# A change to a kernel

A Trainium2 kernel in raw Bass. Each change is traced through the code before it is run; then its result is given, and at the end why.

## The inputs

From the reference program:

~~~python
kernel_name = 'mk_adaln_d1_jaxref_r4_8db7de'
~~~

The reference program's inputs, by name, type and shape:

~~~text
L0_attn_in_features: float32 [8, 512, 256]
L0_attn_q_proj_weight: float32 [256, 256]
L0_attn_k_proj_weight: float32 [256, 256]
L0_attn_v_proj_weight: float32 [256, 256]
L0_attn_o_proj_weight: float32 [256, 256]
L0_ffn_ln_g: float32 [256]
L0_ffn_ln_b: float32 [256]
L0_ffn_wq: float32 [256, 256]
L0_ffn_wk: float32 [256, 256]
L0_ffn_wv: float32 [256, 256]
L0_ffn_wo: float32 [256, 256]
L0_ffn_gate_w: float32 [8, 256]
L0_ffn_w1: float32 [8, 256, 1024]
L0_ffn_b1: float32 [8, 1024]
L0_ffn_w2: float32 [8, 1024, 256]
L0_ffn_b2: float32 [8, 256]
L0_c: float32 [8, 256]
L0_wmod: float32 [256, 1536]
~~~

## The kernel

This version passes the check below. Parts that the changes do not touch are left out, as marked.

~~~python
from contextlib import ExitStack
import numpy as np
import concourse.bass as bass
from concourse import mybir
F32 = mybir.dt.float32
BF16 = mybir.dt.bfloat16
I32 = mybir.dt.int32
ALU = mybir.AluOpType
ACT = mybir.ActivationFunctionType
AX_X = mybir.AxisListType.X
P = 128
LN_EPS = 1e-5
GATE_MIN = 0.25
NEWTON = 3
ROOT_STEPS = 3 + 3 * NEWTON
MASKED = -1e30
LEAD = 8
HEADS = (16, 32)
WIDTH = (16, 8)
CAUSAL = (True, False)
M_PARTS = 3
SLICES = 8
FIRST_SLICES = ((0, 4, 6), (0, 3, 5))
Q_COPIES = ((0, 3, False), (0, 2, False), (0, 1, False))
K_COPIES = ((0, 3, True), (1, 2, True), (2, 1, True))
BLANK_SLICES = ((3, 7), (6, 7))
TILES = (1, 2)
TILE_ROWS = (128, 64)
MAX_ROW = 61
ONES_DMAS = 18
UNIT_HEADS = 8
GROUP = 4
BATCHES = 8
LOOPS = BATCHES - 2
UNITS = ((0, 1), (2, 3, 4, 5))
T_STEPS = 4
VALUES_SLOT = 3
ROWS_AFTER = 2
ROWS_SLOT = 1
NORMALISE_SLOT = 2
LN_PIECES = 5 + ROOT_STEPS
def tile_of(a, k):
    return k * TILES[a] // GROUP
def column_of(a, g, k):
    per = GROUP // TILES[a]
    return g % (UNIT_HEADS // GROUP) * per + k % per
def turned(k):
    return (k + GROUP // 2) % GROUP
PIECES = {"qk": 2, "v": 2, "attention_out": 2, "ffn_sum": 2, "expert_in": 2, "expert_out": 8}
SLOTS = GROUP
def in_pieces(*item):
    return [(*item, part) for part in range(PIECES[item[0]])]
def attention(main, lead, beside, handed=(), hand_on=None):
    out, waiting = [], {at: [item] for at, item in handed}
    count = max(len(main), len(lead))
    early = set()
    for p in range(count):
        for k in range(SLOTS):
            if p < len(lead) and k not in early:
                out.append(("maxima", *lead[p], k))
            early.discard(k)
            if p < len(main):
                off, a, s = main[p]
                out.append(("scores", off, a, s, k))
            out += waiting.pop((p, k), [])
            for item in beside.pop(p * SLOTS + k, []):
                if item[0] == "maxima_early":
                    if p + 1 < len(lead):
                        early.add(item[1])
                        out.append(("maxima", *lead[p + 1], item[1]))
                elif item[0] == "values_early":
                    early.add("values")
                    out.append(("values", *main[p]))
                else:
                    out.append(item)
        if p < len(main) and "values" in early:
            early.discard("values")
        elif p < len(main):
            waiting.setdefault((p + 1, VALUES_SLOT), []).append(("values", *main[p]))
        if p < len(main):
            if s % T_STEPS == T_STEPS - 1:
                waiting.setdefault((p + 3, NORMALISE_SLOT), []).append(("normalise", off, a, s // T_STEPS))
        if p < len(lead) and lead[p][2] % GROUP == GROUP - 1:
            waiting.setdefault((p + ROWS_AFTER, ROWS_SLOT), []).append(("max_rows", lead[p][0], lead[p][1], lead[p][2] // GROUP))
    for p, k in sorted(waiting):
        if hand_on is None:
            out += waiting[p, k]
        else:
            hand_on += [((p - count, k), (i[0], i[1] - 1, *i[2:])) for i in waiting[p, k]]
    for slot in sorted(beside):
        assert slot >= count * SLOTS
        out += [item for item in beside[slot] if not item[0].endswith("_early")]
    return out
def place(plan, at, items, every=1):
    for n, item in enumerate(items):
        plan.setdefault(at + n * every, []).append(item)
def place_pieces(plan, ats, items):
    for at, item in zip(ats, items, strict=True):
        place(plan, at, in_pieces(*item))
def steps_of_attention(off, a):
    return [(off, a, s) for s in range(T_STEPS * HEADS[a] // GROUP)]
def layernorm_items(off, n):
    return [("layernorm", off, n, piece) for piece in range(LN_PIECES)]
def place_layernorm(plan, at, off, n, together=1):
    for piece, item in enumerate(layernorm_items(off, n)):
        place(plan, at + piece // together, [item])
def features_items(off, n):
    return [("to_features", off, n, c) for c in range(2)]
def v_items(a, off):
    return [("v", off, a, half) for half in range(2)]
def qk_items(a, off):
    return [("qk", off, a, t, oc) for t in range(2) for oc in range(2)]
def out_items(off):
    return [("attention_out", off, half) for half in range(2)]
def place_experts(plan, off, at):
    place(plan, at, [("head_features", off, 1, 0), ("head_features", off, 1, 1)], 2)
    place_pieces(plan, (at + 4, at + 8), [("ffn_sum", off, 0), ("ffn_sum", off, 1)])
    place(plan, at + 10, [("keep_x", off + 1)])
    for j, start in ((0, at + 12), (1, at + 12 + 4 * SLOTS)):
        place_pieces(plan, (start + 1, start + 2), [("expert_in", off, j, n) for n in range(2)])
        plan[start + 3] += [("gelu", off, j, n) for n in range(2)]
        plan[start + 3] += [("maxima_early", 0), ("maxima_early", 1), ("values_early",), ("maxima_early", 2), ("maxima_early", 3)]
        for n in range(2, 4):
            plan[start + 3] += [*in_pieces("expert_in", off, j, n), ("gelu", off, j, n)]
        if j == 0:
            plan[start + 3].append(("load_expert_in", off, 1))
        place(plan, start + 5, in_pieces("expert_out", off, j)[:2])
        place(plan, start + 9, in_pieces("expert_out", off, j)[2:])
        if j == 0:
            plan[start + 14].append(("load_expert_out", off, 1))
def sections():
    start = [("load_x", 0), *layernorm_items(0, 0)]
    before = [("load_mod", 0), *features_items(0, 0), ("load_x", 1)]
    for item in v_items(0, 0) + qk_items(0, 0):
        before += in_pieces(*item)
    before += [("stacks", 0, 0), ("stacks", 0, 1), *layernorm_items(1, 0), *features_items(1, 0),
               ("load_residual", 0), ("load_gate", 0)]
    ahead = steps_of_attention(0, 0) + steps_of_attention(1, 0)
    before += attention([], ahead[:LEAD], {})
    beside = {}
    place_pieces(beside, (1, 5, 9, 13), qk_items(0, 1))
    place(beside, 18, [("stacks", 1, 0)])
    place(beside, 36, [("stacks", 1, 1)])
    for item in v_items(0, 1):
        beside.setdefault(67, []).extend(in_pieces(*item))
    place(beside, 76, [("head_features", 0, 0, 0), ("head_features", 0, 0, 1)])
    place_pieces(beside, (78, 80), out_items(0))
    place(beside, 82, [("load_residual", 1)])
    place_layernorm(beside, 82, 0, 1, 4)
    place(beside, 87, [("ffn_input", 0, 0), ("ffn_input", 0, 1), ("load_mod", 1)])
    place(beside, 93, features_items(0, 1))
    place_layernorm(beside, 90, 0, 2, 4)
    place(beside, 96, features_items(0, 2))
    place_pieces(beside, (98, 100), v_items(1, 0))
    place_pieces(beside, (103, 106, 109, 112), qk_items(1, 0))
    place(beside, 114, [("stacks", 0, 2), ("stacks", 0, 3), ("keep_v", 0), ("keep_x", 0)])
    first = []
    before += attention(steps_of_attention(0, 0) + steps_of_attention(1, 0), ahead[LEAD:], beside, hand_on=first)
    before += attention([], steps_of_attention(0, 1)[:LEAD], {}, hand_on=first)
    first = sorted((at, (i[0], i[1] + 1, *i[2:])) for at, i in first)
    n1 = SLOTS * T_STEPS * HEADS[1] // GROUP
    beside = {}
    place(beside, 0, [("load_x", 2), ("load_expert_in", 0, 0), ("load_expert_out", 0, 0), ("stacks", 0, 4)])
    place(beside, 2, [("bias_part", 0, 0), ("bias_columns", 0)])
    place(beside, 12, [("head_features", 1, 0, 0), ("head_features", 1, 0, 1)], 2)
    place_layernorm(beside, 12, 2, 0)
    place_pieces(beside, (22, 27), out_items(1))
    place(beside, 28, [("load_residual", 2)])
    place(beside, 30, features_items(2, 0), 2)
    place_pieces(beside, (34, 37), v_items(0, 2))
    place(beside, 35, [("stacks", 0, 5)])
    place_pieces(beside, (40, 44, 48, 52), qk_items(0, 2))
    place(beside, 32, layernorm_items(1, 1), 2)
    place(beside, 66, [("ffn_input", 1, 0), ("ffn_input", 1, 1), ("load_mod", 2)])
    place(beside, 78, features_items(1, 1), 2)
    place_layernorm(beside, 76, 1, 2)
    place(beside, 71, [("stacks", 2, 0)])
    place(beside, 96, features_items(1, 2), 2)
    place_pieces(beside, (100, 104), v_items(1, 1))
    place(beside, 103, [("stacks", 2, 1)])
    place_pieces(beside, (108, 112, 117, 121), qk_items(1, 1))
    place(beside, n1 + 7, [("stacks", 1, 2), ("keep_v", 1)])
    place(beside, n1 + 35, [("stacks", 1, 3)])
    place_experts(beside, 0, n1 + 12)
    place(beside, n1 + 64, [("load_gate", 1)])
    ahead = steps_of_attention(0, 1)[LEAD:] + steps_of_attention(2, 0) + steps_of_attention(1, 1)[:LEAD]
    left = []
    loop = attention(steps_of_attention(0, 1) + steps_of_attention(2, 0), ahead, beside, first, left)
    assert first == sorted(left)
    beside = {}
    place(beside, 0, [("stacks", 0, 4), ("load_expert_in", 0, 0), ("load_expert_out", 0, 0)])
    place(beside, 2, [("bias_part", 0, 0), ("bias_columns", 0)])
    place(beside, 12, [("head_features", 1, 0, 0), ("head_features", 1, 0, 1)], 2)
    place_pieces(beside, (15, 18), out_items(1))
    place_layernorm(beside, 20, 1, 1, 2)
    place(beside, 29, [("ffn_input", 1, 0), ("ffn_input", 1, 1)])
    place(beside, 40, features_items(1, 1), 2)
    place_layernorm(beside, 36, 1, 2, 2)
    place(beside, 35, [("stacks", 0, 5)])
    place(beside, 50, features_items(1, 2), 2)
    place_pieces(beside, (54, 58), v_items(1, 1))
    place_pieces(beside, (63, 68, 73, 78), qk_items(1, 1))
    for u, at in zip(UNITS[1], (88, 103, 135, 167), strict=True):
        place(beside, at, [("stacks", 1, u)])
    place(beside, n1 + 3, [("keep_v", 1)])
    place_experts(beside, 0, n1 + 12)
    place(beside, n1 + 48, [("load_gate", 1), ("load_expert_in", 1, 0), ("load_expert_out", 1, 0)])
    place(beside, n1 + 56, [("bias_part", 1, 0), ("bias_columns", 1)])
    place_experts(beside, 1, 2 * n1)
    ahead = steps_of_attention(0, 1)[LEAD:] + steps_of_attention(1, 1)
    after = attention(steps_of_attention(0, 1) + steps_of_attention(1, 1), ahead, beside, first)
    after = [item for item in after if item != ("keep_x", 2)]
    return (("start", start), ("before", before), ("loop", loop), ("after", after))
def banks_of(item):
    kind = item[0]
    if kind == "scores":
        return ["scores%d" % (item[4] % 2)]
    if kind == "maxima":
        return ["max%d" % ((GROUP * item[3] + item[4]) % 3)]
    if kind in ("max_rows", "normalise", "head_features", "attention_out"):
        return ["misc"]
    if kind == "values":
        return ["out"] if item[3] % 4 == 0 else []
    if kind in ("to_features", "qk", "v", "ffn_sum", "expert_out"):
        return ["side"]
    if kind == "expert_in":
        return [("side", "misc")[item[3] % 2]]
    return []
BANKS = ("scores0", "scores1", "max0", "max1", "max2", "out", "misc", "side")
def number_fills(plan):
    begun = dict.fromkeys(BANKS, 0)
    fills, per_loop = {}, {}
    for name, items in plan:
        count = dict.fromkeys(BANKS, 0)
        unfinished = set()
        assert len(set(items)) == len(items)
        for item in items:
            if item[0] in PIECES and item[-1]:
                fills[name, item] = fills[name, (*item[:-1], 0)]
                if item[-1] == PIECES[item[0]] - 1:
                    unfinished.remove(fills[name, item][0][0])
                continue
            fills[name, item] = []
            for bank in banks_of(item):
                assert bank not in unfinished, (name, item)
                if item[0] in PIECES:
                    unfinished.add(bank)
                fills[name, item].append((bank, begun[bank] + count[bank]))
                count[bank] += 1
        turns = (LOOPS if name == "loop" else 1)
# ... lines 251 to 255 left out
def build(nc, x, wq1, wk1, wv1, wo1, ln_g, ln_b, wq2, wk2, wv2, wo2, w1, b1, w2, b2, c, wmod, out):
    _, S, D = x.shape
    E, _, F = w1.shape
    T = S // P
    C = D // P
    FT = F // P
    EXP_TOK = S // 2
    assert S == 512 and D == 256 and T == 4 and C == 2 and EXP_TOK == 256
    plan = sections()
    fills, per_loop = number_fills(plan)
    q_dram = [nc.dram_tensor("q_parts0", (2, SLICES, D, S), BF16, kind="Internal").ap(),
              nc.dram_tensor("q_parts1", (2, C, SLICES, P, S), BF16, kind="Internal").ap()]
    k_dram = [nc.dram_tensor("k_parts0", (2, SLICES, D, S), BF16, kind="Internal").ap(),
              nc.dram_tensor("k_parts1", (2, C, SLICES, P, S), BF16, kind="Internal").ap()]
    mod_dram = nc.dram_tensor("mod_rows", (BATCHES, 4 * D), F32, kind="Internal").ap()
    with ExitStack() as ctx:
        def sb(name, shape, dt=F32):
            return ctx.enter_context(nc.sbuf_tensor(name, shape, dt))
        def psum(name, shape):
            return ctx.enter_context(nc.psum_tensor(name, shape, F32))
        def sem(name):
            return ctx.enter_context(nc.semaphore(name))
# ... lines 278 to 331 left out
        gate_tmp = hidden_T[0:BATCHES, 4:8, :].rearrange("b (k i) d -> b k i d", k=2)
        def stage(tile, at, shape):
            n = shape[0] * shape[1]
            flat_tile = tile[:, :, :].rearrange("p a s -> p (a s)")[:, at:at + n]
            return flat_tile.rearrange("p (c d) -> p c d", c=shape[0])
        stage_w = [stage(w_in, C * D * i, (C, D)) for i in range(4)]
# ... lines 338 to 389 left out
        def number(fill, turn):
            bank, n = fill
            return n if turn is None else turn * per_loop[bank] + n
        def wait(eng, semaphore, value):
            if isinstance(value, int) and value <= 0:
                return
            eng.wait_ge(semaphore, value)
        def wait_apart(eng, semaphore, value):
            wait(eng, semaphore, value)
            if not isinstance(value, int):
                eng.sem_inc(waits_passed, 1)
        def filled_by(name, item):
            return fills[name, item] if (name, item) in fills else fills[name, (*item, 0)]
        def walk(eng, share, in_pieces=False, notes=None, start=False):
            notes = {} if notes is None else notes
            for name, items in plan:
# ... lines 406 to 423 left out
        def previous(a, b):
            if a == 0:
                return (1, b - 1) if not isinstance(b, int) or b > 1 else (0, b)
            return (0, b + 2) if not isinstance(b, int) or b + 2 <= BATCHES else (1, b)
        def buffer_of(u, b):
            if isinstance(b, int) and (b == 0 and u < 2 or b == BATCHES - 1 and u >= 2):
                return (u + 1) % 3
            return u % 3
# ... lines 432 to 445 left out
        def unit_of(a, h):
            return UNITS[a][h // UNIT_HEADS]
# ... lines 448 to 452 left out
        def _(sp):
# ... lines 454 to 456 left out
            def load_x(b, turn, f):
                wait_apart(sp, normed_made[0], T * b)
                sp.dma_start(x_in[:, :, :], x[b].rearrange("(t p) d -> p t d", p=P)).then_inc(x_loaded, 16)
            def load_residual(b, turn, f):
                wait_apart(sp, x1_made, 2 * b)
                sp.dma_start(x_again[:, :, :], x[b].rearrange("(t p) d -> p t d", p=P)).then_inc(residual_loaded, 16)
            def load_mod(b, turn, f):
                wait_apart(sp, ffn_x_made, T * b)
                sp.dma_start(mod_bc[:, :, :].rearrange("p v d -> p (v d)"),
                             mod_dram[b, 0:3 * D].partition_broadcast(P)).then_inc(mod_loaded, 16)
            def load_gate(b, turn, f):
                wait_apart(sp, y_made, 2 * b + 1)
                sp.dma_start(gb_bc[:, :], mod_dram[b, 3 * D:4 * D].partition_broadcast(P)).then_inc(gate_loaded, 16)
                for j in range(2):
                    sp.dma_start(b2_bc[:, j, :], b2[(b * 2 + j) % E].partition_broadcast(P)).then_inc(gate_loaded, 16)
            hidden_fill = {}
            def expert_in(b, turn, f, j, n):
                hidden_fill[0] = f[0]
            def load_expert_in(b, turn, f, j):
                e = (b * 2 + j) % E
                if j == 0:
                    wait_apart(sp, y_made, 2 * b + 1)
                else:
                    bank, _ = hidden_fill[0]
                    wait_apart(sp, filled[bank], number(hidden_fill[0], turn) + 1)
                sp.dma_start(w_in[:, :, :], w1[e].rearrange("(c p) n -> p c n", p=P)).then_inc(w_in_loaded, 16)
            def load_expert_out(b, turn, f, j):
                e = (b * 2 + j) % E
                wait_apart(sp, y_made, 2 * b + j + 1)
                sp.dma_start(w_out[:, :, :], w2[e].rearrange("(f p) n -> p f n", p=P)).then_inc(w_out_loaded, 16)
            def qk(b, turn, f, a, t, oc):
                n = 2 * t + oc
                wait_apart(sp, split_made[a], 4 * b + n + 1)
                dram = (q_dram, k_dram)[t][a][b % 2]
                dst = dram[:, oc * P:(oc + 1) * P, :] if a == 0 else dram[oc]
                dst = dst.rearrange("i p s -> p i s")
                for at, (part, n, again) in zip(FIRST_SLICES[a], (Q_COPIES, K_COPIES)[t], strict=True):
                    src = parts[t][:, part:part + 1, oc, :].broadcast_to([P, n, S]) if again else parts[t][:, part:part + n, oc, :]
                    sp.dma_start(dst[:, at:at + n, :], src).then_inc(parts_stored[a], 16)
            def stacks(b, turn, f, u):
                a = 0 if u in UNITS[0] else 1
# ... lines 498 to 506 left out
                for dram, stack, pieces in ((q_dram, q_stack, ((0, TILE_ROWS[a]),)),
# ... lines 508 to 511 left out
                    for t in range(TILES[a]):
                        dst = stack[buf][t * TILE_ROWS[a]:(t + 1) * TILE_ROWS[a], 0:columns, :]
                        dst = dst.rearrange("r (g k) s -> r g (k s)", k=per)
                        for lo, hi in pieces:
                            sp.dma_start(dst[lo:hi], src[t][lo:hi]).then_inc(stack_loaded[u], 16)
            def max_rows(b, turn, f, a, g):
                groups = HEADS[a] // GROUP
                u = unit_of(a, g * GROUP)
                per, at = GROUP // TILES[a], column_of(a, g, 0)
                wait_apart(sp, max_split[a], 4 * groups * b + 4 * g + 4)
                for m in range(M_PARTS):
                    dst = q_stack[buffer_of(u, b)][MAX_ROW + m:P:TILE_ROWS[a], at:at + per, :]
                    sp.dma_start(dst.rearrange("p h (q t) -> p (h q) t", t=P), max_parts[:, g % 2, m, :]).then_inc(max_stored[a][g % 2], 16)
            def expert_out(b, turn, f, j):
                wait_apart(sp, y_made, 2 * b + j + 2)
                half = out[b].rearrange("(j t p) d -> j p t d", j=2, p=P)[j]
                sp.dma_start(half, y_out[:, j, :, :]).then_inc(y_stored[j], 16)
            walk(sp, {"load_x": load_x}, start=True)
            with nc.allow_non_contiguous_dma("a few kilobytes"):
# ... lines 531 to 568 left out
        def _(pool):
# ... lines 570 to 581 left out
            def qk(b, turn, f, a, t, oc):
                n = 4 * b + 2 * t + oc
                buf = (2 * t + oc) % 2
                bank, _ = f[0]
                wait_apart(pool, drained[bank], number(f[0], turn) + 1)
                if t == 0 and oc == 0:
                    other, count = previous(a, b)
                    wait_apart(pool, parts_stored[other], 16 * copies * count)
                pool.tensor_copy(parts[t][:, 1, oc, :], rest[:, buf, :]).then_inc(second_made[a], 1)
                wait(pool, second_made[a], n + 1)
                pool.tensor_tensor(parts[t][:, 2, oc, :], rest[:, buf, :], parts[t][:, 1, oc, :], ALU.subtract)\
                    .then_inc(split_made[a], 1)
            def max_rows(b, turn, f, a, g):
                groups = HEADS[a] // GROUP
                n = 4 * groups * b + 4 * g
# ... lines 597 to 611 left out
                pool.tensor_tensor(max_parts[:, buf, 2, :], max_rest[:, buf, :], max_parts[:, buf, 1, :],
                                   ALU.subtract).then_inc(max_split[a], 1)
            def scores(b, turn, f, a, s, k):
                if not CAUSAL[a] or k < GROUP - 1:
                    return
                bank, _ = f[0]
                wait_apart(pool, drained[bank], number(f[0], turn) + 1)
                q0 = (s % T) * P
                tile = probs[s % 2][:, :, q0:q0 + P]
                pool.affine_select(out=tile, in_=tile, compare_op=ALU.is_ge, fill=0.0, base=0,
                                   pattern=[[0, GROUP], [1, P]], channel_multiplier=-1).then_inc(masked_made, 1)
            def ffn_input(b, turn, f, half):
                for t in range(2 * half, 2 * half + 2):
                    wait(pool, normed_made[1], T * b + t + 1)
                    pool.tensor_tensor(ffn_x[:, t, :], normed[1][:, t, :], mod_bc[:, 1, :], ALU.mult).then_inc(ffn_scaled, 1)
                for t in range(2 * half, 2 * half + 2):
                    wait(pool, ffn_scaled, T * b + t + 1)
                    pool.tensor_tensor(ffn_x[:, t, :], ffn_x[:, t, :], mod_bc[:, 2, :], ALU.add).then_inc(ffn_x_made, 1)
            def attention_out(b, turn, f, half):
                (bank, _), = f
                rows = slice(2 * half, 2 * half + 2)
                wait(pool, residual_loaded, 16 * (b + 1))
                wait(pool, drained[bank], number(f[0], turn) + 1)
                pool.tensor_tensor(x1[:, rows, :], x1[:, rows, :], x_again[:, rows, :], ALU.add).then_inc(x1_made, 1)
            def expert_out(b, turn, f, j):
                (bank, _), = f
                wait(pool, res_made, T * (b + 1))
                wait(pool, drained[bank], number(f[0], turn) + 1)
                pool.tensor_tensor(y_out[:, j, :, :], y_out[:, j, :, :], x_res[:, 2 * j:2 * j + 2, :], ALU.add)\
                    .then_inc(y_made, 1)
            def bias_part(b, turn, f, piece):
                wait(pool, gate_loaded, 48 * (b + 1))
                for j in range(2):
                    pool.tensor_tensor(b2_bc[:, j, :], b2_bc[:, j, :], gb_bc[:, :], ALU.mult).then_inc(bias_gated, 1)
                wait(pool, x1_made, 2 * (b + 1))
                for j in range(2):
                    wait(pool, bias_gated, 2 * b + j + 1)
                    for t in range(2 * j, 2 * j + 2):
                        pool.tensor_tensor(x_res[:, t, :], x1[:, t, :], b2_bc[:, j, :], ALU.add).then_inc(res_made, 1)
            walk(pool, {"qk": qk, "max_rows": max_rows, "scores": scores, "ffn_input": ffn_input, "bias_part": bias_part,
                        "attention_out": attention_out, "expert_out": expert_out})
        @block.scalar
        def _(act):
            act.wait_ge(small_in, 64)
            nc.scalar.activation(silu[:, 0, :, :], c_T[:, :, :], ACT.Exp, scale=-1.0).then_inc(silu_exp, 1)
            def qk(b, turn, f, a, t, oc):
                (bank, n), = f
                wait(act, filled[bank], number(f[0], turn) + 1)
                if t == 0 and oc == 0:
                    other, count = previous(a, b)
                    wait(act, parts_stored[other], 16 * copies * count)
                nc.scalar.activation(parts[t][:, 0, oc, :], region[bank], ACT.Copy).then_inc(top_made[a], 1)
            def v(b, turn, f, a, half):
                (bank, n), = f
                wait(act, filled[bank], number(f[0], turn) + 1)
                d = WIDTH[a]
                dst = v_tile[0] if a == 0 else v_next
                nc.scalar.activation(dst[:, 2 * half:2 * half + 2, :, 0:d],
                                     region[bank].rearrange("p (t h d) -> p t h d", t=2, d=d), ACT.Copy)\
                    .then_inc(drained[bank], 1)
            def to_features(b, turn, f, n, cc):
                if n == 0:
                    return
                (bank, _), = f
                wait(act, filled[bank], number(f[0], turn) + 1)
                if n == 1:
                    nc.scalar.activation(ffn_xT_next[:, cc, :], region[bank], ACT.Copy).then_inc(drained[bank], 1)
                else:
                    nc.scalar.activation(act_T[:, cc, :], region[bank], ACT.Identity, bias=lnb_T[:, cc:cc + 1],
                                         scale=lng_T[:, cc:cc + 1]).then_inc(drained[bank], 1)
            def scores(b, turn, f, a, s, k):
                q0 = (s % T) * P if CAUSAL[a] else 0
                if k == 0:
                    if s >= 2:
                        wait(act, values_done[a], steps_of[a] * b + s - 1)
                    else:
                        other, count = previous(a, b)
                        wait(act, values_done[other], steps_of[other] * count - 1 + s)
                bank, _ = f[0]
                wait(act, filled[bank], number(f[0], turn) + 1)
                nc.scalar.activation(probs[s % 2][:, k, q0:S], region[bank][:, q0:S], ACT.Exp,
                                     scale=float(WIDTH[a]) ** -0.5).then_inc(drained[bank], 1)
            def values(b, turn, f, a, s):
                if s % T != T - 1:
                    return
# ... lines 697 to 705 left out
                nc.scalar.activation(out_raw[:, g % 2, :], outb[:, :], ACT.Copy).then_inc(drained["out"], 1)
            def head_features(b, turn, f, a, cc):
                (bank, _), = f
                wait(act, filled[bank], number(f[0], turn) + 1)
                nc.scalar.activation(heads_T[:, cc, :], region[bank], ACT.Copy).then_inc(drained[bank], 1)
            hidden_fill = {}
            def expert_in(b, turn, f, j, n):
                hidden_fill[n] = f[0]
            def gelu(b, turn, f, j, n):
                bank, _ = hidden_fill[n]
                wait(act, filled[bank], number(hidden_fill[n], turn) + 1)
                if n == 0:
                    wait(act, b1_made, 2 * (b + 1))
                    if j == 1:
                        wait(act, y_made, 2 * b + 2)
                for k in range(2):
                    ins = nc.scalar.activation(hidden_T[:, 2 * n + k, :], region[bank][:, k * 256:(k + 1) * 256],
                                               ACT.Gelu, bias=b1_cur[:, j, 2 * n + k:2 * n + k + 1])
                ins.then_inc(drained[bank], 1)
            def keep_v(b, turn, f):
                wait(act, values_done[1], steps_of[1] * b)
                nc.scalar.activation(v_tile[1][:, :, :, 0:WIDTH[1]], v_next[:, :, :, :], ACT.Copy).then_inc(v_kept, 1)
            def ffn_sum(b, turn, f, mc):
                sum_fill[0] = f[0]
            sum_fill = {}
            def keep_x(b, turn, f):
                if sum_fill:
                    bank, _ = sum_fill[0]
                    wait(act, drained[bank], number(sum_fill[0], turn) + 1)
                nc.scalar.activation(ffn_xT[:, :, :], ffn_xT_next[:, :, :], ACT.Copy).then_inc(x_kept, 1)
# ... lines 736 to 739 left out
        def _(pe):
# ... lines 741 to 774 left out
            def start_fill(f, turn):
                bank, _ = f
                wait(pe, drained[bank], number(f, turn))
            def to_features(b, turn, f, n, cc):
                (bank, _), = f
                start_fill(f[0], turn)
                if n == 1:
                    wait(pe, ffn_x_made, T * (b + 1))
                    src = ffn_x
                else:
                    wait(pe, normed_made[n], T * (b + 1))
                    src = normed[n % 2]
                for t in range(T):
                    ins = pe.transpose(region[bank][:, t * P:(t + 1) * P], src[:, t, cc * P:(cc + 1) * P], ident[:, :])
                ins.then_inc(filled[bank], 1)
            def wait_drained(fs, turn, into=None):
                for bank, n in {bank: (bank, n) for bank, n in sorted(fs)}.values():
                    if bank != into:
                        wait(pe, drained[bank], number((bank, n), turn) + 1)
            features_fill, scores_fill = {}, {}
            def to_features_noted(b, turn, f, n, cc):
                to_features(b, turn, f, n, cc)
                features_fill[n, cc] = f[0]
            def qk(b, turn, f, a, t, oc, cc):
                (bank, _), = f
                if cc == 0:
                    if t == 0 and oc == 0:
                        wait_drained([features_fill[2 * a, c2] for c2 in range(C)], turn, bank)
                    start_fill(f[0], turn)
                ins = pe.matmul(region[bank], w_qkv[a][t][:, cc, oc * P:(oc + 1) * P], act_T[:, cc, :],
                                start=(cc == 0), stop=(cc == C - 1))
                if cc == C - 1:
                    ins.then_inc(filled[bank], 1)
            def v(b, turn, f, a, half, k):
                (bank, _), = f
                if k == 0:
                    if half == 0:
                        wait_drained([features_fill[2 * a, cc] for cc in range(C)], turn, bank)
                    start_fill(f[0], turn)
                t = 2 * half + k
                for cc in range(C):
                    ins = pe.matmul(region[bank][:, k * D:(k + 1) * D], act_T[:, cc, t * P:(t + 1) * P],
                                    w_qkv[a][2][:, cc, :], start=(cc == 0), stop=(cc == C - 1))
                if k == 1:
                    ins.then_inc(filled[bank], 1)
            maxima_fill = {}
            def maxima(b, turn, f, a, s, k):
                g, qt = s // T, s % T
                u = unit_of(a, g * GROUP)
# ... lines 824 to 832 left out
                pe.matmul(region[bank][:, 0:keys], q_stack[buf][rows, at, qt * P:(qt + 1) * P],
                          k_stack[buf][rows, at, 0:keys], start=True, stop=True).then_inc(filled[bank], 1)
                maxima_fill[g] = f[0]
            def max_rows(b, turn, f, a, g):
                bank, _ = maxima_fill[g]
                wait(pe, drained[bank], number(maxima_fill[g], turn) + 1)
                start_fill(f[0], turn)
                pe.transpose(misc[0:GROUP * T, 0:P], neg_max[:, g % 2, :], ident[:, :]).then_inc(filled["misc"], 1)
            def scores(b, turn, f, a, s, k):
                g, kt = s // T, s % T
                u = unit_of(a, g * GROUP)
# ... lines 844 to 852 left out
                pe.matmul(region[bank][:, q0:S], k_stack[buf][rows, at, kt * P:(kt + 1) * P], q_stack[buf][rows, at, q0:S],
                          start=True, stop=True).then_inc(filled[bank], 1)
                scores_fill[s % 2] = f[0]
            def values(b, turn, f, a, s):
                g, kt = s // T, s % T
                q0 = kt * P if CAUSAL[a] else 0
# ... lines 859 to 870 left out
                ins.then_inc(values_done[a], 1)
            def normalise(b, turn, f, a, g):
                wait(pe, drained["out"], out_number(b, a, g) + 1)
                start_fill(f[0], turn)
                for t in range(T):
                    ins = pe.transpose(misc[:, t * P:(t + 1) * P], out_raw[:, g % 2, t * P:(t + 1) * P], ident[:, :])
                ins.then_inc(filled["misc"], 1)
            def out_number(b, a, g):
                first, second = (h // GROUP for h in HEADS)
                other, count = previous(a, b)
                if a == 0:
                    return first * b + (second * count if other == 1 else 0) + g
                return second * b + first * (count if other == 0 else BATCHES) + g
            def head_features(b, turn, f, a, cc):
                (bank, _), = f
                start_fill(f[0], turn)
                if cc == 0:
                    wait(pe, drained["misc"], number(turned_fill[0], turn) + 1)
                for t in range(T):
                    ins = pe.transpose(region[bank][:, t * P:(t + 1) * P], heads[:, t, cc * P:(cc + 1) * P], ident[:, :])
                ins.then_inc(filled[bank], 1)
                heads_fill[cc] = f[0]
            heads_fill = {}
            turned_fill = {}
            def normalise_noted(b, turn, f, a, g):
                normalise(b, turn, f, a, g)
                turned_fill[0] = f[0]
            def attention_out(b, turn, f, half, k):
                (bank, _), = f
                if k == 0:
                    start_fill(f[0], turn)
                t = 2 * half + k
                for cc in range(C):
                    ins = pe.matmul(region[bank][:, k * D:(k + 1) * D], heads_T[:, cc, t * P:(t + 1) * P],
                                    w_o[0][:, cc, :], start=(cc == 0), stop=(cc == C - 1))
                if k == 1:
                    ins.then_inc(filled[bank], 1)
            def ffn_sum(b, turn, f, mc, cc):
                (bank, _), = f
                if cc == 0:
                    wait_drained(heads_fill.values(), turn, bank)
                    start_fill(f[0], turn)
                ins = pe.matmul(region[bank], w_o[1][:, cc, mc * P:(mc + 1) * P], heads_T[:, cc, :],
                                start=(cc == 0), stop=(cc == C - 1))
                if cc == C - 1:
                    ins.then_inc(filled[bank], 1)
                sum_fill[mc] = f[0]
            sum_fill = {}
            hidden_fill = {}
            def expert_in(b, turn, f, j, n, k):
                (bank, _), = f
                if n == 0 and k == 0:
                    wait(pe, w_in_loaded, 16 * (2 * b + j + 1))
                    if j == 0:
                        wait_drained(sum_fill.values(), turn, bank)
                if k == 0:
                    start_fill(f[0], turn)
# ... lines 928 to 935 left out
            def expert_out(b, turn, f, j, part):
                (bank, _), = f
                if part == 0:
                    wait(pe, w_out_loaded, 16 * (2 * b + j + 1))
                    wait_drained(hidden_fill.values(), turn, bank)
                    start_fill(f[0], turn)
                k, first = part // 4, part % 4 * 2
                for ft in range(first, first + 2):
                    ins = pe.matmul(region[bank][:, k * D:(k + 1) * D], hidden_T[:, ft, k * P:(k + 1) * P],
                                    w_out[:, ft, :], start=(ft == 0), stop=(ft == FT - 1))
                if part == 7:
                    ins.then_inc(filled[bank], 1)
# ... lines 948 to 952 left out
        def _(dve):
# ... lines 954 to 957 left out
                def then(ins):
                    ins.then_inc(rstd_made[n], 1)
# ... lines 960 to 1000 left out
            def to_features(b, turn, f, n, cc):
                if n:
                    return
                (bank, _), = f
                if cc == 0:
                    v.tensor_copy(mod_cur[:, :], mod_T[:, :, bass.ds(b, 1)].rearrange("p k b -> p (k b)"))\
                        .then_inc(mod_cur_made, 1)
                wait(dve, filled[bank], number(f[0], turn) + 1)
                if cc == 0:
                    wait(dve, mod_cur_made, b + 1)
                v.tensor_scalar(act_T[:, cc, :], region[bank], mod_cur[:, C + cc:C + cc + 1], mod_cur[:, cc:cc + 1],
                                ALU.mult, ALU.add).then_inc(drained[bank], 1)
            def qk(b, turn, f, a, t, oc):
                (bank, _), = f
                n = 2 * t + oc
                wait(dve, top_made[a], 4 * b + n + 1)
                if n >= 2:
                    wait(dve, split_made[a], 4 * b + n - 1)
                else:
                    other, count = previous(a, b)
                    wait(dve, split_made[other], 4 * count)
                v.tensor_tensor(rest[:, n % 2, :], region[bank], parts[t][:, 0, oc, :], ALU.subtract)\
                    .then_inc(drained[bank], 1)
            def maxima(b, turn, f, a, s, k):
                g, qt = s // T, s % T
                bank, _ = f[0]
                (wait_apart if CAUSAL[a] else wait)(dve, filled[bank], number(f[0], turn) + 1)
                at = turned(k) * T + qt
                dst = neg_max[:, g % 2, at:at + 1]
                if CAUSAL[a]:
                    keys = (qt + 1) * P
                    v.tensor_tensor_reduce(region[bank][:, 0:keys], region[bank][:, 0:keys], causal[:, S - keys:S],
                                           1.0, -3e38, ALU.add, ALU.max, dst).then_inc(drained[bank], 1)
                else:
                    v.tensor_reduce(dst, region[bank], AX_X, ALU.max).then_inc(drained[bank], 1)
            def max_rows(b, turn, f, a, g):
                wait(dve, filled["misc"], number(f[0], turn) + 1)
                groups = [h // GROUP for h in HEADS]
                if g >= 2:
                    wait(dve, max_split[a], 4 * groups[a] * b + 4 * (g - 1))
                else:
                    other, count = previous(a, b)
                    wait(dve, max_split[other], 4 * groups[other] * count)
                v.tensor_scalar(max_row[:, g % 2, :], misc[0:GROUP * T, 0:P], -1.0, None, ALU.mult)\
                    .then_inc(drained["misc"], 1)
            def normalise(b, turn, f, a, g):
                groups = HEADS[a] // GROUP
                d = WIDTH[a]
                wait(dve, filled["misc"], number(f[0], turn) + 1)
                turned = misc[:, :].rearrange("p (t k r) -> p t k r", t=T, k=GROUP)
                inv = inv_sum[:, :].rearrange("p (t k) -> p t k", t=T)
                v.reciprocal(inv, turned[:, :, :, d]).then_inc(sums_inverted[a], 1)
                wait(dve, sums_inverted[a], groups * b + g + 1)
                dst = heads[:, :, g * GROUP * d:(g + 1) * GROUP * d].rearrange("p t (k d) -> p t k d", d=d)
                v.tensor_tensor(dst, turned[:, :, :, 0:d], inv.unsqueeze(3).broadcast_to([P, T, GROUP, d]), ALU.mult)\
                    .then_inc(drained["misc"], 1)
            def attention_out(b, turn, f, half):
                (bank, _), = f
                wait(dve, filled[bank], number(f[0], turn) + 1)
                if half == 0:
                    wait(dve, mod_loaded, 16 * (b + 1))
                    wait(dve, res_made, T * b)
                rows = slice(2 * half, 2 * half + 2)
                v.tensor_tensor(x1[:, rows, :], region[bank].rearrange("p (t d) -> p t d", t=2),
                                mod_bc[:, 0:1, :].broadcast_to([P, 2, D]), ALU.mult).then_inc(drained[bank], 1)
            def bias_columns(b, turn, f):
                if not isinstance(b, int) or b > 0:
                    wait(dve, y_made, 2 * b + 1)
                for j in range(2):
                    v.tensor_copy(b1_cur[:, j, :], b1_T[:, bass.ds(((b * 2 + j) % E) * FT, FT)]).then_inc(b1_made, 1)
            def ffn_sum(b, turn, f, mc):
                (bank, _), = f
                wait(dve, filled[bank], number(f[0], turn) + 1)
                wait(dve, x_kept, b + 1)
                v.tensor_tensor(expert_xT[:, mc, :], region[bank], ffn_xT[:, mc, :], ALU.add).then_inc(drained[bank], 1)
            def expert_out(b, turn, f, j):
                (bank, _), = f
                wait(dve, filled[bank], number(f[0], turn) + 1)
                wait(dve, y_stored[j], 16 * b + 1)
                v.tensor_tensor(y_out[:, j, :, :], region[bank].rearrange("p (t d) -> p t d", t=2),
                                gb_bc[:, :].unsqueeze(1).broadcast_to([P, 2, D]), ALU.mult).then_inc(drained[bank], 1)
            walk(dve, {"layernorm": layernorm}, start=True)
            dve.wait_ge(silu_exp, 1)
            v.tensor_scalar(silu[:, 1, :, :], silu[:, 0, :, :], 1.0, None, ALU.add).then_inc(silu_step, 1)
            dve.wait_ge(silu_step, 1)
            v.reciprocal(silu[:, 2, :, :], silu[:, 1, :, :]).then_inc(silu_step, 1)
# ... lines 1087 to 1118 left out
            for k, row in ((0, 0), (1, 3)):
                v.scalar_tensor_tensor(out=mod_row[:, row, :], in0=gate_tmp[:, k, 0, :], scalar=-1.0,
                                       in1=gate_tmp[:, k, 1, :], op0=ALU.add, op1=ALU.mult).then_inc(mod_rows_made, 1)
            v.tensor_scalar(mod_row[:, 1, :], region["scores1"][0:BATCHES, D:2 * D], 1.0, None, ALU.add).then_inc(mod_rows_made, 1)
            v.tensor_copy(mod_row[:, 2, :], region["scores1"][0:BATCHES, 0:D]).then_inc(mod_rows_made, 1)
            dve.wait_ge(pro_filled, n + 5)
            cols = region["side"][:, 0:2 * C * BATCHES].rearrange("p (k b) -> p k b", b=BATCHES)
            v.tensor_copy(mod_T[:, 0:C, :], cols[:, 0:C, :]).then_inc(mod_rows_made, 1)
            v.tensor_scalar(mod_T[:, C:2 * C, :], cols[:, C:2 * C, :], 1.0, None, ALU.add).then_inc(mod_rows_made, 1)
            dve.wait_ge(mod_rows_made, 6)
            dve.wait_ge(const_made, 7)
# ... lines 1130 to 1132 left out
_INS = ["L0_attn_in_features", "L0_attn_q_proj_weight", "L0_attn_k_proj_weight", "L0_attn_v_proj_weight",
        "L0_attn_o_proj_weight", "L0_ffn_ln_g", "L0_ffn_ln_b", "L0_ffn_wq", "L0_ffn_wk", "L0_ffn_wv", "L0_ffn_wo",
        "L0_ffn_w1", "L0_ffn_b1", "L0_ffn_w2", "L0_ffn_b2", "L0_c", "L0_wmod"]
_OUTS = [((8, 512, 256), "float32")]
def kernel(**inputs):
# ... lines 1138 to 1141 left out
    for name in _INS:
        a = np.ascontiguousarray(inputs[name])
        arrays[f"in_{name}_dram"] = a
        args.append(nc.dram_tensor(f"in_{name}_dram", a.shape, mybir.dt.from_np(a.dtype), kind="ExternalInput").ap())
    for i, (shape, dtype) in enumerate(_OUTS):
        dt = mybir.dt.from_np(np.dtype(dtype))
        args.append(nc.dram_tensor(f"out_{i}_dram", shape, dt, kind="ExternalOutput").ap())
# ... lines 1149 to 1152 left out
~~~

## The check

Each version is built for the chip and then run in the instruction-level simulator with its race detector on. The run must end, and the outputs must be finite and agree with the reference within bounds. A version can fail by a data race, a semaphore race, a deadlock, NaN or inf, wrong values, a read of memory that it has not written, or a refusal by the build. The simulator fills memory that was never written with NaN and refuses most reads of bytes that still belong to an earlier tile.

## Change 1, to the kernel above

~~~diff
--- before.py
+++ after.py
@@ -34,10 +34,10 @@
 LOOPS = BATCHES - 2
 UNITS = ((0, 1), (2, 3, 4, 5))
 T_STEPS = 4
-VALUES_SLOT = 3
-ROWS_AFTER = 2
-ROWS_SLOT = 1
-NORMALISE_SLOT = 2
+VALUES_SLOT = (3, 1)
+ROWS_AFTER = 1
+NORMALISE_AFTER = 2
+LAST_SLOT = 3
 LN_PIECES = 5 + ROOT_STEPS
 def tile_of(a, k):
     return k * TILES[a] // GROUP
@@ -51,37 +51,42 @@
 def in_pieces(*item):
     return [(*item, part) for part in range(PIECES[item[0]])]
 def attention(main, lead, beside, handed=(), hand_on=None):
-    out, waiting = [], {at: [item] for at, item in handed}
+    out, waiting = [], {}
+    for at, item in handed:
+        waiting.setdefault(at, []).append(item)
     count = max(len(main), len(lead))
     early = set()
     for p in range(count):
-        for k in range(SLOTS):
-            if p < len(lead) and k not in early:
-                out.append(("maxima", *lead[p], k))
-            early.discard(k)
-            if p < len(main):
-                off, a, s = main[p]
-                out.append(("scores", off, a, s, k))
-            out += waiting.pop((p, k), [])
-            for item in beside.pop(p * SLOTS + k, []):
-                if item[0] == "maxima_early":
-                    if p + 1 < len(lead):
-                        early.add(item[1])
-                        out.append(("maxima", *lead[p + 1], item[1]))
-                elif item[0] == "values_early":
-                    early.add("values")
-                    out.append(("values", *main[p]))
-                else:
-                    out.append(item)
+        for half in (range(2), range(2, SLOTS)):
+            for k in half:
+                if p < len(lead) and k not in early:
+                    out.append(("maxima", *lead[p], k))
+                early.discard(k)
+                if p < len(main):
+                    out.append(("scores", *main[p], k))
+            for k in half:
+                out += waiting.pop((p, k), [])
+            for k in half:
+                for item in beside.pop(p * SLOTS + k, []):
+                    if item[0] == "maxima_early":
+                        if p + 1 < len(lead):
+                            early.add(item[1])
+                            out.append(("maxima", *lead[p + 1], item[1]))
+                    elif item[0] == "values_early":
+                        early.add("values")
+                        out.append(("values", *main[p]))
+                    else:
+                        out.append(item)
         if p < len(main) and "values" in early:
             early.discard("values")
         elif p < len(main):
-            waiting.setdefault((p + 1, VALUES_SLOT), []).append(("values", *main[p]))
+            waiting.setdefault((p + 1, VALUES_SLOT[main[p][1]]), []).append(("values", *main[p]))
         if p < len(main):
+            off, a, s = main[p]
             if s % T_STEPS == T_STEPS - 1:
-                waiting.setdefault((p + 3, NORMALISE_SLOT), []).append(("normalise", off, a, s // T_STEPS))
+                waiting.setdefault((p + NORMALISE_AFTER, LAST_SLOT), []).append(("normalise", off, a, s // T_STEPS))
         if p < len(lead) and lead[p][2] % GROUP == GROUP - 1:
-            waiting.setdefault((p + ROWS_AFTER, ROWS_SLOT), []).append(("max_rows", lead[p][0], lead[p][1], lead[p][2] // GROUP))
+            waiting.setdefault((p + ROWS_AFTER, LAST_SLOT), []).append(("max_rows", lead[p][0], lead[p][1], lead[p][2] // GROUP))
     for p, k in sorted(waiting):
         if hand_on is None:
             out += waiting[p, k]
@@ -97,6 +102,9 @@
 def place_pieces(plan, ats, items):
     for at, item in zip(ats, items, strict=True):
         place(plan, at, in_pieces(*item))
+def place_together(plan, ats, items):
+    for at, item in zip(ats, items, strict=True):
+        plan.setdefault(at, []).extend(in_pieces(*item))
 def steps_of_attention(off, a):
     return [(off, a, s) for s in range(T_STEPS * HEADS[a] // GROUP)]
 def layernorm_items(off, n):
@@ -162,23 +170,23 @@
     beside = {}
     place(beside, 0, [("load_x", 2), ("load_expert_in", 0, 0), ("load_expert_out", 0, 0), ("stacks", 0, 4)])
     place(beside, 2, [("bias_part", 0, 0), ("bias_columns", 0)])
-    place(beside, 12, [("head_features", 1, 0, 0), ("head_features", 1, 0, 1)], 2)
+    place(beside, 11, [("head_features", 1, 0, 0), ("head_features", 1, 0, 1)], 4)
     place_layernorm(beside, 12, 2, 0)
-    place_pieces(beside, (22, 27), out_items(1))
+    place_together(beside, (23, 27), out_items(1))
     place(beside, 28, [("load_residual", 2)])
-    place(beside, 30, features_items(2, 0), 2)
-    place_pieces(beside, (34, 37), v_items(0, 2))
+    place(beside, 31, features_items(2, 0), 4)
+    place_together(beside, (39, 43), v_items(0, 2))
     place(beside, 35, [("stacks", 0, 5)])
-    place_pieces(beside, (40, 44, 48, 52), qk_items(0, 2))
-    place(beside, 32, layernorm_items(1, 1), 2)
-    place(beside, 66, [("ffn_input", 1, 0), ("ffn_input", 1, 1), ("load_mod", 2)])
-    place(beside, 78, features_items(1, 1), 2)
-    place_layernorm(beside, 76, 1, 2)
+    place_together(beside, (47, 51, 55, 59), qk_items(0, 2))
+    place(beside, 34, layernorm_items(1, 1), 2)
+    place(beside, 68, [("ffn_input", 1, 0), ("ffn_input", 1, 1), ("load_mod", 2)])
+    place(beside, 79, features_items(1, 1), 4)
+    place_layernorm(beside, 78, 1, 2)
     place(beside, 71, [("stacks", 2, 0)])
-    place(beside, 96, features_items(1, 2), 2)
-    place_pieces(beside, (100, 104), v_items(1, 1))
+    place(beside, 97, features_items(1, 2), 2)
+    place_together(beside, (103, 107), v_items(1, 1))
     place(beside, 103, [("stacks", 2, 1)])
-    place_pieces(beside, (108, 112, 117, 121), qk_items(1, 1))
+    place_together(beside, (111, 115, 119, 123), qk_items(1, 1))
     place(beside, n1 + 7, [("stacks", 1, 2), ("keep_v", 1)])
     place(beside, n1 + 35, [("stacks", 1, 3)])
     place_experts(beside, 0, n1 + 12)
@@ -190,16 +198,16 @@
     beside = {}
     place(beside, 0, [("stacks", 0, 4), ("load_expert_in", 0, 0), ("load_expert_out", 0, 0)])
     place(beside, 2, [("bias_part", 0, 0), ("bias_columns", 0)])
-    place(beside, 12, [("head_features", 1, 0, 0), ("head_features", 1, 0, 1)], 2)
-    place_pieces(beside, (15, 18), out_items(1))
-    place_layernorm(beside, 20, 1, 1, 2)
-    place(beside, 29, [("ffn_input", 1, 0), ("ffn_input", 1, 1)])
-    place(beside, 40, features_items(1, 1), 2)
-    place_layernorm(beside, 36, 1, 2, 2)
+    place(beside, 11, [("head_features", 1, 0, 0), ("head_features", 1, 0, 1)], 4)
+    place_together(beside, (19, 23), out_items(1))
+    place_layernorm(beside, 26, 1, 1, 2)
+    place(beside, 35, [("ffn_input", 1, 0), ("ffn_input", 1, 1)])
+    place(beside, 43, features_items(1, 1), 4)
+    place_layernorm(beside, 42, 1, 2, 2)
     place(beside, 35, [("stacks", 0, 5)])
-    place(beside, 50, features_items(1, 2), 2)
-    place_pieces(beside, (54, 58), v_items(1, 1))
-    place_pieces(beside, (63, 68, 73, 78), qk_items(1, 1))
+    place(beside, 53, features_items(1, 2), 2)
+    place_together(beside, (59, 63), v_items(1, 1))
+    place_together(beside, (67, 71, 75, 79), qk_items(1, 1))
     for u, at in zip(UNITS[1], (88, 103, 135, 167), strict=True):
         place(beside, at, [("stacks", 1, u)])
     place(beside, n1 + 3, [("keep_v", 1)])
~~~

### Trace

**1. The diff by hunk.**
- Constants: values slot becomes 3 for a=0 and 1 for a=1. `max_rows` moves from (p+2,1) to (p+1,3), and `normalise` from (p+3,2) to (p+2,3). Banks touched: misc, out, max0-2.
- `attention`: handed items that share a key are now gathered in one list of `waiting`. Each step is emitted as two halves: maxima and scores for two k, then waiting items of both slots, then beside items of both.
- `place_together`: new; it puts both pieces of an item in one slot.
- Loop beside: `head_features` 11/15, `attention_out` 23/27, features 31/35, v 39/43, qk 47..59, layernorm(1,1) 34..66, `ffn_input` 68, features(1,1) 79/83, layernorm(1,2) 78..94, features(1,2) 97/99, v 103/107, qk 111..123. These use misc, side, act_T, heads_T, ffn_x and parts.
- After beside: the same items are moved similarly (11/15, 19/23, 26..34, 35, 43/47, 42..50, 53/55, 59/63, 67..79).
- No engine body, shape or operand changes. No new operand needs a legality check, and no space is added.

**2. Does `assert first == sorted(left)` still hold?** In "before", the last main step is (1,0,15) at p=31 of 32. Its values item goes to (32,3), handed as (0,3). Its normalise goes to (33,3), handed as (1,3). The lead-only call of eight steps puts group 1's rows at (8,3), also handed as (0,3). The offsets lose 1 and regain 1: values 1, normalise 1, max_rows 0. In the loop, main has 32+16=48 steps and lead 24+16+8=48. p=47 gives values (2,0,15) → (0,3) offset 1, normalise → (1,3) offset 1, and rows of (1,1,7) → (0,3) offset 0. Both lists are sorted, so they are equal. Two items now share (0,3), and `waiting.setdefault(at, []).append(item)` keeps both.

**3. Can the new order split a two-piece fill?** The assertion is `assert bank not in unfinished`. Items moved by `place_together` are adjacent. Experts start at n1+24=152: `expert_in` n=0 (side) has pieces at 153 and 154, n=1 (misc) at 154 and 155. Slots 154 and 155 are in one half, where waiting items at slot 3 precede all beside items, so no misc item intervenes. In "before", `attention_out` uses 78,79 and 80,81, each pair in one half. The side-bank lists keep slot order and do not overlap. Closed.

**4. Can any engine wait on a later item?** All engines walk one list, so each wait needs its producer earlier.
- `max_rows` at (p+1,3) waits on `drained[bank]` of `maxima_fill[g]`, filled at p or, with early maxima, p-1.
- Values(p) at (p+1,1) or (p+1,3) needs the four exponentials of p, already listed. Scores s at k=0 wait for values s-2, listed at p-1. The handed values (1,0,15) is at p=0, and scores (0,1,1), which need it, are at p=1.
- `normalise` at (p+2,3) waits on `drained["out"]`, copied by ACT in values(p) at p+1.

At the a=1 to a=0 boundary, values(31) is at (32,1), its normalise at (33,3), and values(2,0,0) at (33,3), appended after the normalise. No cycle appears.

**5. Does `number` remain right for handed fills?** `maxima_fill[1]` before the loop is the last fill of its bank, ordinal begun-1. At turn t the formula adds t*per_loop, which is the last fill of turn t-1. The loop ends with the same eight-step lead. `scores_fill[1]` is likewise the last scores1 fill before entry; scores (0,1,0) only rewrites key 0 before the handed values. In the loop both match.

**6. Is probs overwritten too soon?** At p+1 the exponentials go to `probs[(s+1) % 2]`, while values(p) reads the other buffer. Parity also alternates at boundaries, since 16 and 32 are even. The ACT wait on `values_done` orders reuse. At 152+3 `values_early` falls in half 2 of p=38; values(37) is popped before it, in half 1 for a=1 or half 2 for a=0. PSUM accumulation order in "out" therefore stays s by s.

**7. v tiles.** In "before", v(1) writes `v_tile[0]` at slot 67, p=16 half 2. Values(0,0,15) is waiting at (16,3), and waiting items come first. ACT's write waits on `filled` of the later matmul; the Trainium skill's TensorEngine page says matmuls complete in program order, so the last read is done. In the loop, `keep_v` at 136 waits for all values of a=1, whose last is at (32,1). In "after", `keep_v` at 131 is in half 2 of p=32, after (32,1), and the next reader is at (33,1). That closes.

**8. Are `heads` complete when turned?** The loop's handed normalise is at (1,3), and `head_features` are at p=2 and p=3. The next write to heads is at (5,3), and DVE waits there for `filled["misc"]`, later in PE order than both transposes. For a=1: last normalise (33,3), `head_features` 140/142 (p=35), next normalise (37,3). In "before": (17,3), then 76 (p=19), then (21,3). `start_fill` on misc also makes PE wait for every earlier misc drain.

**9. heads_T and act_T.** `attention_out` at 23 follows the normalise at slot 23; `start_fill` covers the heads_T drains. Features(2,0) 31/35 precede v 39 and qk 47..59; `start_fill` on side includes their drains. Features(1,2) at 97 overwrite act_T only after a later PE fill. In "after" features 53/55 precede v 59. Nothing reads a half-written act_T.

**10. Layernorm chains.** LN_PIECES = 5+3+9 = 17. Loop: layernorm(2,0) 12..28, (1,1) 34..66, `ffn_input` 68, (1,2) 78..94, features 97. After: 26..34, `ffn_input` 35, 42..50, features 53. x1 is ready from `attention_out` at 27 and 23. The chains do not overlap. `load_mod` follows `ffn_input` in its own list, so its `ffn_x_made` 8 is reachable for batch 2. The layernorm guards are in omitted lines and remain open, but relative order is kept.

**11. Stacks and rows.** qk(2) ends at 59, before stacks 71; qk(1,1) ends at 123, before 135, and in "after" at 79, before 88. `max_rows` DMAs start earlier, yet follow group g's drained maxima, and are on SP after the unit's stacks. DVE's `max_split` waits name groups whose rows items are at least four steps older. Parts reuse stays behind `parts_stored`. The full bodies of stacks and `buffer_free` are omitted.

**12. Out_raw.** Values of group g copy to `out_raw[:, g % 2, :]` at p+1. Normalise g-2 is now earlier than before, so the guard in the omitted ACT lines has its producer listed.

**13. Weighing.** No printed line yields a failure. The riskiest new access is the earlier read of `neg_max` and `out_raw` by PE on misc, closed by `wait(pe, drained[bank], number(maxima_fill[g], turn) + 1)` and `wait(pe, drained["out"], out_number(b, a, g) + 1)`. The remaining doubt lies in omitted guards. The forecast is that the version passes.

Verdict before the run: it passes the check (chance of passing: 86 in 100).

### Result

The version passed the check.

## Why change 1 passed

A near version deadlocked:

~~~text
DeadlockException: Deadlock detected!
simulate(): machine quiescent with 8 timeline(s) still parked — deadlock:
  Core 0: PE waits for SP, SP waits for PL, PL waits for ACT, ACT waits for PE.
  The program has branches, so an instruction said to be still to come may never run.
  Core 0: PE is stuck at I-4919 (RegisterAlu, just before kernel.py:859): max_stored11 (Sem169) is 0 and must be >= 48. SP I-299 (DMACopy, kernel.py:530) would add 16, but comes 9 instructions after I-286, where SP is stuck; 29 more instructions would add to it.
[cut]
~~~

From that version to this one:

~~~diff
--- before.py
+++ after.py
@@ -52,5 +52,7 @@
     return [(*item, part) for part in range(PIECES[item[0]])]
 def attention(main, lead, beside, handed=(), hand_on=None):
-    out, waiting = [], {at: [item] for at, item in handed}
+    out, waiting = [], {}
+    for at, item in handed:
+        waiting.setdefault(at, []).append(item)
     count = max(len(main), len(lead))
     early = set()
~~~

The riskiest place is the handover into the loop. `ROWS_AFTER = 1` with `LAST_SLOT = 3` puts `max_rows` of attention 1, group 1 at (8,3) of the eight-step lead call, so it is handed on as (0,3). The values item of (1,0,15) also lands at (0,3). The line that keeps both is `waiting.setdefault(at, []).append(item)`.

The near version kept `{at: [item] for at, item in handed}`. A dict comprehension keeps only the last item per key, and in the sorted list "max_rows" precedes "values", so the rows item vanished for every engine. `assert first == sorted(left)` compares the lists, so it could not notice.

The message fits. `max_stored11` is `max_stored[1][1]`, the odd groups of attention 1. It stood at 0 where PE needed 48, which is `M_PARTS` = 3 DMAs of 16. The near version's lines below `attention` sit six lower than in the printed kernel, so its line 859 is the matmul of `scores`: PE stopped in `scores`, likely for group 1, at a wait in omitted lines. The next increments, likely those of group 3, sat behind an SP that waited through Pool and ACT on PE.

The rule comes from the code: each handed item must be emitted once, because later semaphore counts assume it.

The trace in hindsight. Step 2 decided it: it found that "Two items now share (0,3)" and closed this with the `setdefault` line. It did not say that the old comprehension would lose one item, nor that the assertion cannot see such a loss. The recount agrees: 32 main steps before the loop, 48 in it, n1 = 128, experts at 152, and 17 layernorm pieces. Steps 10, 11 and 12 leaned on omitted guards (layernorm, stacks, `buffer_free`, the ACT copy). The pass settles these for the simulator only; a run on a chip was not run.

To carry over. When a change of schedule constants makes two handed-over items share a slot key, check that the container receiving them keeps a list per key, since a comparison of the handover lists does not test how they are consumed.
